# Geographic neighbour attention and history attention, giving sigmoid cosine scores per user

A Trainium2 kernel in Tile, and a series of changes to it. Each change is traced through the code, then its result is given.

A node phase walks 23 × 17 tiles of 128 items in batches of two: indirect DMAs gather 32 neighbour rows per item, VectorE and ScalarE form two softmax attentions, and finished rows go to the DRAM tensors `table` (row sum plus 128 columns) and `ttab`. A user phase then walks 128 users per partition in 25 groups of four history items: four gathers fill an `h` slot, TensorE transposes the rows, VectorE multiplies by the transposed target, and TensorE with ScalarE computes the hidden layer and the scores in PSUM, 3 and 6 steps behind. After each user, `weights`, `exponents` and `ended` turn the scores into `num` and `den`, using the row sums collected in `hsum`. A last phase sums over all users with a matmul by `ones` and writes the sigmoid of a cosine. Tile derives every semaphore wait and slot release, while the manual schedules keep the listed engines in code order.

## The inputs

The reference program's inputs, by name, type and shape:

~~~text
r_history: int32 [16384, 100]
r_target: int32 [16384]
L0_rec_near_pois: int32 [50000, 32]
L0_rec_E_in: float32 [50001, 32]
L0_rec_E_out: float32 [50001, 32]
L0_rec_E_hist: float32 [50001, 64]
L0_rec_E_tgt: float32 [50001, 64]
L0_rec_W1: float32 [128, 128]
L0_rec_b1: float32 [128]
L0_rec_W2: float32 [1, 128]
~~~

## The kernel

This version passes the check below.

~~~python
import math
from contextlib import ExitStack
import concourse.bass as bass
import concourse.tile as tile
from concourse import mybir
from concourse.bass import ds
from concourse.masks import make_identity
from concourse._compat import with_exitstack
F32 = mybir.dt.float32
I32 = mybir.dt.int32
U8 = mybir.dt.uint8
E = mybir.EngineType
AF = mybir.ActivationFunctionType
ALU = mybir.AluOpType
AX = mybir.AxisListType
P = 128
ITEMS = 50001
K = 32
G = 32
DE = 64
D = 128
HID = 128
B = 16384
L = 100
EPS = 1e-8
NSUB = 17
NITER = -(-ITEMS // (P * NSUB))
ROWS = NITER * P * NSUB
UC = B // P
BSUB = 4
LG = 4
NG = L // LG
W = 1 + D
LAG = 3
M = 2
HBUF = 20
@with_exitstack
def kernel_body(
    ctx: ExitStack,
    tc: tile.TileContext,
    history: bass.AP,
    target: bass.AP,
    near: bass.AP,
    egeo: bass.AP,
    ehist: bass.AP,
    etgt: bass.AP,
    w1: bass.AP,
    b1: bass.AP,
    w2: bass.AP,
    out: bass.AP,
):
    nc = tc.nc
    const = ctx.enter_context(tc.tile_pool(name="const", bufs=1))
    dram = ctx.enter_context(tc.tile_pool(name="dram", bufs=1, space=bass.MemoryType.DRAM))
    table = dram.tile([ROWS, W], F32, name="table")
    ttab = dram.tile([ROWS, D], F32, name="ttab")
    ident = const.tile([P, P], F32, name="ident")
    make_identity(nc, ident)
    ones = const.tile([P, P], F32, name="ones")
    nc.vector.memset(ones, 1.0)
    b1_sb = const.tile([HID, 1], F32, name="b1_sb")
    nc.sync.dma_start(b1_sb, b1.rearrange("(h o) -> h o", o=1))
    w2_sb = const.tile([HID, 1], F32, name="w2_sb")
    nc.sync.dma_start(w2_sb, w2.rearrange("o h -> h o"))
    w1_sb = const.tile([HID, D], F32, name="w1_sb")
    nc.sync.dma_start(w1_sb, w1)
    w1T = const.tile([D, HID], F32, name="w1T")
    pick = const.tile([HID, NG, NG], F32, name="pick")
    nc.vector.memset(pick, 0.0)
    for g in range(NG):
        nc.vector.tensor_copy(pick[:, g, g : g + 1], w2_sb)
    with tc.tile_pool(name="wps", bufs=1, space=bass.MemoryType.PSUM) as wps:
        w1_ps = wps.tile([D, HID], F32, name="w1_ps")
        nc.tensor.transpose(w1_ps, w1_sb, ident)
        nc.vector.tensor_copy(w1T, w1_ps)
    scale = 1.0 / math.sqrt(G)
    near_v = near.rearrange("(i p j) k -> i p j k", p=P, j=NSUB)
    egeo_v = egeo.rearrange("(i p j) d -> i p j d", p=P, j=NSUB)
    ehist_v = ehist.rearrange("(i p j) d -> i p j d", p=P, j=NSUB)
    table_v = table.rearrange("(i p j) d -> i p j d", p=P, j=NSUB)
    ttab_v = ttab.rearrange("(i p j) d -> i p j d", p=P, j=NSUB)
    nc.scalar.dma_start(ttab[0 : ITEMS - 1, 0:DE], etgt[0 : ITEMS - 1, :])
    nc.scalar.dma_start(ttab[ITEMS - 1 : ITEMS, 0:DE], etgt[ITEMS - 1 : ITEMS, :])
    with (
        tc.manual_schedule(engines={E.Activation, E.DVE, E.SP}),
        tc.tile_pool(name="n_in", bufs=2) as n_in,
        tc.tile_pool(name="n_v", bufs=4) as n_v,
        tc.tile_pool(name="n_p", bufs=1) as n_p,
        tc.tile_pool(name="n_s", bufs=3) as n_s,
        tc.tile_pool(name="n_ps", bufs=2, space=bass.MemoryType.PSUM) as n_ps,
    ):
        its = {}
        subs = {}
        def load(it):
            nidx = n_in.tile([P, NSUB, K], I32, name="nidx")
            nc.sync.dma_start(nidx, near_v[it])
            own = n_in.tile([P, NSUB, 2 * G], F32, name="own")
            nc.sync.dma_start(own, egeo_v[it])
            row = n_in.tile([P, NSUB, W + G], F32, name="row")
            nc.sync.dma_start(row[:, :, 1 : 1 + DE], ehist_v[it])
            its[it] = (nidx, own, row)
        def gather(b):
            v = n_v.tile([P, M, K, 2, G], F32, name="v")
            subs[b]["v"] = v
            for m, s in enumerate(subs[b]["tiles"]):
                it, j = divmod(s, NSUB)
                if j == NSUB // 2 and it + 1 < NITER:
                    load(it + 1)
                nidx = its[it][0]
                for k in range(K):
                    nc.gpsimd.indirect_dma_start(
                        out=v[:, m, k].rearrange("p t d -> p (t d)"),
                        out_offset=None,
                        in_=egeo,
                        in_offset=bass.IndirectOffsetOnAxis(ap=nidx[:, j, k : k + 1], axis=0),
                    )
        def products(b):
            n = len(subs[b]["tiles"])
            v = subs[b]["v"][:, 0:n]
            own_ps = n_ps.tile([P, M, 1, 2 * G], F32, name="own_ps")
            for m, s in enumerate(subs[b]["tiles"]):
                it, j = divmod(s, NSUB)
                nc.scalar.copy(own_ps[:, m, 0, :], its[it][1][:, j, :])
            prod = n_p.tile([P, M, K, 2, G], F32, name="prod")
            nc.vector.tensor_tensor(
                prod[:, 0:n].rearrange("p m k t d -> p m k (t d)"),
                v.rearrange("p m k t d -> p m k (t d)"),
                own_ps[:, 0:n].to_broadcast([P, n, K, 2 * G]),
                ALU.mult,
            )
            sc = n_s.tile([P, M, 2, K], F32, name="sc")
            nc.vector.tensor_reduce(
                sc[:, 0:n].rearrange("p m t k -> p m k t"), prod[:, 0:n], AX.X, ALU.add
            )
            top = n_s.tile([P, M, 2], F32, name="top")
            nc.vector.tensor_reduce(top[:, 0:n], sc[:, 0:n], AX.X, ALU.max)
            nc.vector.tensor_scalar(top[:, 0:n], top[:, 0:n], -scale, None, ALU.mult)
            ex = n_ps.tile([P, M, 2, K], F32, name="ex")
            tot = n_s.tile([P, M, 2, 1], F32, name="tot")
            for m in range(n):
                for t in range(2):
                    nc.scalar.activation(
                        ex[:, m, t, :],
                        sc[:, m, t, :],
                        AF.Exp,
                        bias=top[:, m, t : t + 1],
                        scale=scale,
                        accum_out=tot[:, m, t, :],
                    )
            subs[b]["ex"] = (ex, tot)
        def attended(b):
            n = len(subs[b]["tiles"])
            ex, tot = subs[b]["ex"]
            wv = n_p.tile([P, M, 2, G, K], F32, name="wv")
            for m in range(n):
                for t in range(2):
                    nc.vector.tensor_tensor(
                        wv[:, m, t].rearrange("p d k -> p k d"),
                        subs[b]["v"][:, m, :, t, :],
                        ex[:, m, t, :].rearrange("p (k o) -> p k o", o=1).to_broadcast([P, K, G]),
                        ALU.mult,
                    )
            nc.vector.reciprocal(tot[:, 0:n], tot[:, 0:n])
            att = n_s.tile([P, M, 2, G], F32, name="att")
            nc.vector.tensor_reduce(att[:, 0:n], wv[:, 0:n], AX.X, ALU.add)
            for m, s in enumerate(subs[b]["tiles"]):
                it, j = divmod(s, NSUB)
                nc.vector.tensor_tensor(
                    its[it][2][:, j, 1 + DE : W].rearrange("p (t d) -> p t d", t=2),
                    att[:, m],
                    tot[:, m].to_broadcast([P, 2, G]),
                    ALU.mult,
                )
        def finish(b):
            for s in subs.pop(b)["tiles"]:
                it, j = divmod(s, NSUB)
                row = its[it][2]
                if j == NSUB - 1 or (it == NITER - 1 and j == NSUB - 2):
                    j0 = NSUB - 1 if it == NITER - 1 and j == NSUB - 1 else 0
                    js = slice(j0, j + 1)
                    nc.scalar.copy(row[:, js, W : W + G], row[:, js, 1 + DE : 1 + DE + G])
                    nc.vector.tensor_reduce(row[:, js, 0], row[:, js, 1:W], AX.X, ALU.add)
                    nc.scalar.dma_start(
                        ttab_v[it][:, js, DE:D], row[:, js, 1 + DE + G : W + G]
                    )
                    nc.scalar.dma_start(table_v[it][:, js, :], row[:, js, 0:W])
                if j == NSUB - 1:
                    del its[it]
        NT = NITER * NSUB
        batches = [range(s, min(s + M, NT)) for s in range(0, NT, M)]
        load(0)
        for b in range(len(batches) + 3):
            if b < len(batches):
                subs[b] = {"tiles": batches[b]}
                gather(b)
            if 0 <= b - 2 < len(batches):
                attended(b - 2)
            if 0 <= b - 1 < len(batches):
                products(b - 1)
            if 0 <= b - 3:
                finish(b - 3)
    num = const.tile([P, UC], F32, name="num")
    den = const.tile([P, UC], F32, name="den")
    tsum = const.tile([P, UC], F32, name="tsum")
    tsq = const.tile([P, UC], F32, name="tsq")
    hist_v = history.rearrange("(p i j) l -> i p j l", p=P, j=BSUB)
    tidx = const.tile([P, UC], I32, name="tidx")
    nc.scalar.dma_start(tidx, target.rearrange("(p c) -> p c", p=P))
    tidf = const.tile([P, UC], F32, name="tidf")
    nc.vector.tensor_copy(tidf, tidx)
    with (
        tc.manual_schedule(engines={E.PE, E.Activation, E.DVE, E.SP, E.Pool}),
        tc.tile_pool(name="u_in", bufs=4) as u_in,
        tc.tile_pool(name="u_t", bufs=3) as u_t,
        tc.tile_pool(name="u_h", bufs=HBUF) as u_h,
        tc.tile_pool(name="u_x", bufs=6) as u_x,
        tc.tile_pool(name="u_z", bufs=6) as u_z,
        tc.tile_pool(name="u_s", bufs=3) as u_s,
        tc.tile_pool(name="ps_t", bufs=3, space=bass.MemoryType.PSUM) as ps_t,
        tc.tile_pool(name="ps_z", bufs=3, space=bass.MemoryType.PSUM) as ps_z,
        tc.tile_pool(name="ps_s", bufs=2, space=bass.MemoryType.PSUM) as ps_s,
    ):
        users, hists = {}, {}
        rows, hT, xT, z = {}, {}, {}, {}
        def history_of(i):
            hists[i] = u_in.tile([P, BSUB, L], I32, name="hidx")
            nc.sync.dma_start(hists[i], hist_v[i])
        def target_rows(c):
            t = u_t.tile([P, D], F32, name="t")
            nc.gpsimd.indirect_dma_start(
                out=t,
                out_offset=None,
                in_=ttab[0:ITEMS, :],
                in_offset=bass.IndirectOffsetOnAxis(ap=tidx[:, c : c + 1], axis=0),
            )
            users[c] = {"t": t, "hidx": hists[c // BSUB][:, c % BSUB, :]}
        def target_work(c):
            u = users[c]
            t = u["t"]
            tT_ps = ps_t.tile([P, LG, P], F32, name="hT_ps")
            nc.tensor.transpose(tT_ps[:, 0, :], t, ident)
            tT = u_t.tile([D, 1, P], F32, name="tT")
            nc.vector.tensor_copy(tT[:, 0, :], tT_ps[:, 0, :])
            u["tT"] = tT
            nc.vector.tensor_reduce(tsum[:, c : c + 1], t, AX.X, ALU.add)
            junk = u_t.tile([P, D], F32, name="junk")
            nc.scalar.activation(junk, t, AF.Square, accum_out=tsq[:, c : c + 1])
            keep = u_s.tile([P, L], F32, name="keep")
            idf = u_s.tile([P, L], F32, name="idf")
            nc.vector.tensor_copy(idf, u["hidx"])
            nc.vector.tensor_scalar(keep, idf, 0.0, None, ALU.not_equal)
            nc.vector.scalar_tensor_tensor(
                keep, idf, tidf[:, c : c + 1], keep, ALU.not_equal, ALU.mult
            )
            u["keep"] = keep
            u["hsum"] = u_s.tile([P, L], F32, name="hsum")
        def gather(s):
            c, g = divmod(s, NG)
            rows[s] = u_h.tile([P, LG, W], F32, name="h")
            for q in range(LG):
                l = g * LG + q
                nc.gpsimd.indirect_dma_start(
                    out=rows[s][:, q, :],
                    out_offset=None,
                    in_=table,
                    in_offset=bass.IndirectOffsetOnAxis(
                        ap=users[c]["hidx"][:, l : l + 1], axis=0
                    ),
                )
        def turn(s):
            c, g = divmod(s, NG)
            hT[s] = ps_t.tile([P, LG, P], F32, name="hT_ps")
            for q in range(LG):
                nc.tensor.transpose(hT[s][:, q, :], rows[s][:, q, 1:W], ident)
        def times_target(s):
            c, g = divmod(s, NG)
            xT[s] = u_x.tile([D, LG, P], F32, name="xT")
            nc.vector.tensor_tensor(
                xT[s], hT.pop(s), users[c]["tT"].to_broadcast([D, LG, P]), ALU.mult
            )
        def sums(s):
            c, g = divmod(s, NG)
            nc.vector.tensor_copy(
                users[c]["hsum"][:, g * LG : (g + 1) * LG],
                rows.pop(s)[:, :, 0:1].rearrange("p q o -> p (q o)"),
            )
        def hidden(s):
            z_ps = ps_z.tile([HID, LG, P], F32, name="z_ps")
            nc.tensor.matmul(z_ps, w1T, xT.pop(s), start=True, stop=True)
            z[s] = u_z.tile([HID, LG, P], F32, name="z")
            nc.scalar.activation(z[s], z_ps, AF.Relu, bias=b1_sb)
        def scored(s):
            c, g = divmod(s, NG)
            if g == 0:
                users[c]["bank"] = ps_s.tile([NG, LG, P], F32, name="bank")
            nc.tensor.matmul(
                users[c]["bank"], pick[:, g, :], z.pop(s), start=g == 0, stop=g == NG - 1
            )
        def weights(c):
            flat = u_t.tile([NG, LG, P], F32, name="flat")
            nc.scalar.copy(flat, users[c].pop("bank"))
            users[c]["flat"] = flat
        def exponents(c):
            flat = users[c].pop("flat")
            score = ps_t.tile([P, LG, P], F32, name="hT_ps")
            for q in range(LG):
                nc.tensor.transpose(score[:, q, 0:NG], flat[:, q, :], ident[0:NG, 0:NG])
            users[c]["ea"] = u_s.tile([P, L], F32, name="ea")
            nc.scalar.activation(
                users[c]["ea"].rearrange("p (g q) -> p q g", q=LG), score[:, :, 0:NG], AF.Exp
            )
        def ended(c):
            u = users.pop(c)
            ea = u["ea"]
            nc.vector.tensor_tensor(ea, ea, u["keep"], ALU.mult)
            nc.vector.tensor_reduce(den[:, c : c + 1], ea, AX.X, ALU.add)
            nc.vector.tensor_tensor(ea, ea, u["hsum"], ALU.mult)
            nc.vector.tensor_reduce(num[:, c : c + 1], ea, AX.X, ALU.add)
        last = UC * NG
        history_of(0)
        history_of(1)
        target_rows(0)
        target_work(0)
        for s in range(last + 2 * LAG + 6):
            c, g = divmod(s, NG)
            if s < last:
                if g == 0 and c % BSUB == 2 and 0 < c // BSUB and c // BSUB + 1 < UC // BSUB:
                    history_of(c // BSUB + 1)
                if g == 5 and c + 1 < UC:
                    target_rows(c + 1)
                gather(s)
                turn(s)
                sums(s)
                times_target(s)
            if 0 <= s - LAG < last:
                hidden(s - LAG)
            if 0 <= s - 2 * LAG < last:
                scored(s - 2 * LAG)
            if s < last and g == 15 and c + 1 < UC:
                target_work(c + 1)
            done, left = divmod(s - 2 * LAG - NG, NG)
            if 0 <= done < UC and left == 0:
                weights(done)
            if 0 <= done < UC and left == 1:
                exponents(done)
            if 0 <= done < UC and left == 4:
                ended(done)
    with (
        tc.tile_pool(name="f_s", bufs=1) as f_s,
        tc.tile_pool(name="f_p", bufs=1, space=bass.MemoryType.PSUM) as f_p,
    ):
        root = f_s.tile([P, UC], F32, name="root")
        nc.scalar.activation(root, den, AF.Sqrt)
        part = f_s.tile([P, UC], F32, name="part")
        nc.vector.reciprocal(root, root)
        nc.vector.tensor_tensor(part, num, root, ALU.mult)
        psum1 = f_s.tile([P, 1], F32, name="psum1")
        nc.vector.tensor_reduce(psum1, part, AX.X, ALU.add)
        s_ps = f_p.tile([P, 1], F32, name="s_ps")
        nc.tensor.matmul(s_ps, ones, psum1, start=True, stop=True)
        s = f_s.tile([P, 1], F32, name="s")
        nc.vector.tensor_copy(s, s_ps)
        n1 = f_s.tile([P, 1], F32, name="n1")
        nc.vector.tensor_tensor(n1, s, s, ALU.mult)
        nc.vector.tensor_scalar(n1, n1, float(D), EPS * EPS, ALU.mult, ALU.max)
        nc.scalar.activation(n1, n1, AF.Sqrt)
        n2 = f_s.tile([P, UC], F32, name="n2")
        nc.vector.tensor_scalar(n2, tsq, EPS * EPS, None, ALU.max)
        nc.scalar.activation(n2, n2, AF.Sqrt)
        nc.vector.tensor_scalar(n2, n2, n1, None, ALU.mult)
        pred = f_s.tile([P, UC], F32, name="pred")
        nc.vector.tensor_scalar(pred, tsum, s, None, ALU.mult)
        nc.vector.reciprocal(n2, n2)
        nc.vector.tensor_tensor(pred, pred, n2, ALU.mult)
        res = f_s.tile([P, UC], F32, name="res")
        nc.scalar.activation(res, pred, AF.Sigmoid)
        nc.sync.dma_start(out.rearrange("(p c) -> p c", p=P), res)
def kernel(
    r_history,
    r_target,
    L0_rec_near_pois,
    L0_rec_E_in,
    L0_rec_E_out,
    L0_rec_E_hist,
    L0_rec_E_tgt,
    L0_rec_W1,
    L0_rec_b1,
    L0_rec_W2,
):
    import numpy as _np
    import concourse.bacc as _bacc
    import concourse.tile as _tile
    from concourse import mybir as _mybir
    from concourse.bass_utils import run_bass_kernel_spmd as _run
    near = _np.asarray(L0_rec_near_pois)
    pad = _np.full((ROWS - near.shape[0], K), ITEMS - 1, dtype=near.dtype)
    egeo = _np.zeros((ROWS, 2 * G), dtype=_np.asarray(L0_rec_E_in).dtype)
    egeo[:ITEMS, :G] = L0_rec_E_in
    egeo[:ITEMS, G:] = L0_rec_E_out
    ehist = _np.zeros((ROWS, DE), dtype=_np.asarray(L0_rec_E_hist).dtype)
    ehist[:ITEMS] = L0_rec_E_hist
    given = {
        "history": r_history,
        "target": r_target,
        "near": _np.concatenate([near, pad], axis=0),
        "egeo": egeo,
        "ehist": ehist,
        "etgt": L0_rec_E_tgt,
        "w1": L0_rec_W1,
        "b1": L0_rec_b1,
        "w2": L0_rec_W2,
    }
    nc = _bacc.Bacc("TRN2", target_bir_lowering=False, num_devices=1)
    arrays, args = {}, []
    for name, a in given.items():
        a = _np.ascontiguousarray(a)
        arrays[f"in_{name}_dram"] = a
        args.append(
            nc.dram_tensor(
                f"in_{name}_dram", a.shape, _mybir.dt.from_np(a.dtype), kind="ExternalInput"
            ).ap()
        )
    args.append(nc.dram_tensor("out_0_dram", (B,), F32, kind="ExternalOutput").ap())
    with _tile.TileContext(nc) as tc:
        kernel_body(tc, *args)
    r = _run(nc, [arrays], core_ids=[0])
    return r.results[0]["out_0_dram"]
~~~

## The check

Each version is built for the chip and then run in the instruction-level simulator with its race detector on. The run must end, and the outputs must be finite and agree with the reference within bounds. A version can fail by a data race (a PSUM bank conflict among them), a semaphore race, a deadlock, NaN or inf, wrong values, a read of memory that it has not written, or a refusal by the build. The simulator fills memory that was never written with NaN and refuses most reads of bytes that still belong to an earlier tile. Tile gives a tile its slot at its first write; tiles of one tag take their slots in the order in which the code first writes them, while other ready work may be reordered; a deadlock over slots is found when the kernel is built.

## Change 1, to the kernel above

~~~diff
--- before.py
+++ after.py
@@ -221,7 +221,7 @@
         tc.tile_pool(name="ps_s", bufs=2, space=bass.MemoryType.PSUM) as ps_s,
     ):
         users, hists = {}, {}
-        rows, hT, xT, z = {}, {}, {}, {}
+        rows, got, hT, xT, z = {}, {}, {}, {}, {}
         def history_of(i):
             hists[i] = u_in.tile([P, BSUB, L], I32, name="hidx")
             nc.sync.dma_start(hists[i], hist_v[i])
@@ -257,15 +257,18 @@
         def gather(s):
             c, g = divmod(s, NG)
             rows[s] = u_h.tile([P, LG, W], F32, name="h")
+            got[s] = []
             for q in range(LG):
                 l = g * LG + q
-                nc.gpsimd.indirect_dma_start(
-                    out=rows[s][:, q, :],
-                    out_offset=None,
-                    in_=table,
-                    in_offset=bass.IndirectOffsetOnAxis(
-                        ap=users[c]["hidx"][:, l : l + 1], axis=0
-                    ),
+                got[s].append(
+                    nc.gpsimd.indirect_dma_start(
+                        out=rows[s][:, q, :],
+                        out_offset=None,
+                        in_=table,
+                        in_offset=bass.IndirectOffsetOnAxis(
+                            ap=users[c]["hidx"][:, l : l + 1], axis=0
+                        ),
+                    )
                 )
         def turn(s):
             c, g = divmod(s, NG)
@@ -278,9 +281,7 @@
             nc.vector.tensor_tensor(
                 xT[s], hT.pop(s), users[c]["tT"].to_broadcast([D, LG, P]), ALU.mult
             )
-        def sums(s):
-            c, g = divmod(s, NG)
-            nc.vector.tensor_copy(
+            copy = nc.vector.tensor_copy(
                 users[c]["hsum"][:, g * LG : (g + 1) * LG],
                 rows.pop(s)[:, :, 0:1].rearrange("p q o -> p (q o)"),
             )
@@ -330,7 +331,6 @@
                     target_rows(c + 1)
                 gather(s)
                 turn(s)
-                sums(s)
                 times_target(s)
             if 0 <= s - LAG < last:
                 hidden(s - LAG)
~~~

The change moves the `hsum` copy out of `sums` to the end of `times_target`, after the multiply into `xT`, and collects the gather instructions in `got`. Two things are to be checked: whether each `h` slot is read by both `turn` and the copy before a later `gather` refills it, and whether VectorE's new fixed order lets the multiply, the copy and the transposes all proceed.

`turn(s)` reads `rows[s][:, q, 1:W]` with four transposes, and `times_target(s)` now ends with `copy = nc.vector.tensor_copy(`, which reads column 0 of the same four rows through `rows.pop(s)[:, :, 0:1]`. All five reads are traced before `gather(s + 20)`, and `HBUF` is 20. The release of an `h` tile depends on every accessor, so the refill waits for the transposes and for the copy. `rows.pop(s)` removes a dictionary entry only, and no later line indexes `rows[s]`.

VectorE's order is multiply(s), copy(s), multiply(s + 1). The multiply waits for the transposes of s, which wait for `gather(s)` and one of three `hT_ps` slots, freed by earlier multiplies, `tT` copies or `Exp` activations. Its `xT` slot is freed by `hidden` three steps on, so four of six are held. The copy waits for the same gathers and writes `hsum`, whose 25 pieces precede `ended(c)`. Every wait points back in code order, so no circle forms.

Verdict: it passes the check.

Result: the version passed the check.

## Change 2, to the kernel above

~~~diff
--- before.py
+++ after.py
@@ -8,7 +8,7 @@
 from concourse._compat import with_exitstack
 F32 = mybir.dt.float32
 I32 = mybir.dt.int32
-U8 = mybir.dt.uint8
+U16 = mybir.dt.uint16
 E = mybir.EngineType
 AF = mybir.ActivationFunctionType
 ALU = mybir.AluOpType
@@ -30,8 +30,8 @@
 BSUB = 4
 LG = 4
 NG = L // LG
-W = 1 + D
-LAG = 3
+W = D + 1
+LS = 4
 M = 2
 HBUF = 20
 @with_exitstack
@@ -96,9 +96,10 @@
             nc.sync.dma_start(nidx, near_v[it])
             own = n_in.tile([P, NSUB, 2 * G], F32, name="own")
             nc.sync.dma_start(own, egeo_v[it])
-            row = n_in.tile([P, NSUB, W + G], F32, name="row")
-            nc.sync.dma_start(row[:, :, 1 : 1 + DE], ehist_v[it])
-            its[it] = (nidx, own, row)
+            row = n_in.tile([P, NSUB, D + G], F32, name="row")
+            nc.sync.dma_start(row[:, :, 0:DE], ehist_v[it])
+            half = n_in.tile([P, NSUB, W], F32, name="half")
+            its[it] = (nidx, own, row, half)
         def gather(b):
             v = n_v.tile([P, M, K, 2, G], F32, name="v")
             subs[b]["v"] = v
@@ -166,7 +167,7 @@
             for m, s in enumerate(subs[b]["tiles"]):
                 it, j = divmod(s, NSUB)
                 nc.vector.tensor_tensor(
-                    its[it][2][:, j, 1 + DE : W].rearrange("p (t d) -> p t d", t=2),
+                    its[it][2][:, j, DE:D].rearrange("p (t d) -> p t d", t=2),
                     att[:, m],
                     tot[:, m].to_broadcast([P, 2, G]),
                     ALU.mult,
@@ -174,16 +175,21 @@
         def finish(b):
             for s in subs.pop(b)["tiles"]:
                 it, j = divmod(s, NSUB)
-                row = its[it][2]
+                row, half = its[it][2:]
                 if j == NSUB - 1 or (it == NITER - 1 and j == NSUB - 2):
                     j0 = NSUB - 1 if it == NITER - 1 and j == NSUB - 1 else 0
                     js = slice(j0, j + 1)
-                    nc.scalar.copy(row[:, js, W : W + G], row[:, js, 1 + DE : 1 + DE + G])
-                    nc.vector.tensor_reduce(row[:, js, 0], row[:, js, 1:W], AX.X, ALU.add)
-                    nc.scalar.dma_start(
-                        ttab_v[it][:, js, DE:D], row[:, js, 1 + DE + G : W + G]
-                    )
-                    nc.scalar.dma_start(table_v[it][:, js, :], row[:, js, 0:W])
+                    nc.scalar.copy(row[:, js, D : D + G], row[:, js, DE : DE + G])
+                    nc.vector.tensor_reduce(half[:, js, D], row[:, js, 0:D], AX.X, ALU.add)
+                    for b2 in range(2):
+                        nc.vector.tensor_copy(
+                            half[:, js, b2 * DE : b2 * DE + DE].bitcast(U16),
+                            row[:, js, 0:D].bitcast(U16).rearrange(
+                                "p j (d b) -> p j b d", b=2
+                            )[:, :, b2, :],
+                        )
+                    nc.scalar.dma_start(ttab_v[it][:, js, DE:D], row[:, js, DE + G : D + G])
+                    nc.scalar.dma_start(table_v[it][:, js, :], half[:, js, :])
                 if j == NSUB - 1:
                     del its[it]
         NT = NITER * NSUB
@@ -213,15 +219,16 @@
         tc.tile_pool(name="u_in", bufs=4) as u_in,
         tc.tile_pool(name="u_t", bufs=3) as u_t,
         tc.tile_pool(name="u_h", bufs=HBUF) as u_h,
-        tc.tile_pool(name="u_x", bufs=6) as u_x,
+        tc.tile_pool(name="u_b", bufs=4) as u_b,
+        tc.tile_pool(name="u_x", bufs=8) as u_x,
         tc.tile_pool(name="u_z", bufs=6) as u_z,
         tc.tile_pool(name="u_s", bufs=3) as u_s,
-        tc.tile_pool(name="ps_t", bufs=3, space=bass.MemoryType.PSUM) as ps_t,
-        tc.tile_pool(name="ps_z", bufs=3, space=bass.MemoryType.PSUM) as ps_z,
+        tc.tile_pool(name="ps_t", bufs=1, space=bass.MemoryType.PSUM) as ps_t,
+        tc.tile_pool(name="ps_z", bufs=5, space=bass.MemoryType.PSUM) as ps_z,
         tc.tile_pool(name="ps_s", bufs=2, space=bass.MemoryType.PSUM) as ps_s,
     ):
         users, hists = {}, {}
-        rows, hT, xT, z = {}, {}, {}, {}
+        rows, halves, xT, z = {}, {}, {}, {}
         def history_of(i):
             hists[i] = u_in.tile([P, BSUB, L], I32, name="hidx")
             nc.sync.dma_start(hists[i], hist_v[i])
@@ -268,21 +275,26 @@
                     ),
                 )
         def turn(s):
-            c, g = divmod(s, NG)
-            hT[s] = ps_t.tile([P, LG, P], F32, name="hT_ps")
+            halves[s] = u_b.tile([P, LG, 2, P], U16, name="hb")
             for q in range(LG):
-                nc.tensor.transpose(hT[s][:, q, :], rows[s][:, q, 1:W], ident)
-        def times_target(s):
-            c, g = divmod(s, NG)
-            xT[s] = u_x.tile([D, LG, P], F32, name="xT")
-            nc.vector.tensor_tensor(
-                xT[s], hT.pop(s), users[c]["tT"].to_broadcast([D, LG, P]), ALU.mult
-            )
+                nc.sync.dma_start_transpose(
+                    out=halves[s][:, q], in_=rows[s][:, q, 0:D].bitcast(U16)
+                )
         def sums(s):
             c, g = divmod(s, NG)
             nc.vector.tensor_copy(
                 users[c]["hsum"][:, g * LG : (g + 1) * LG],
-                rows.pop(s)[:, :, 0:1].rearrange("p q o -> p (q o)"),
+                rows.pop(s)[:, :, D : D + 1].rearrange("p q o -> p (q o)"),
+            )
+        def times_target(s):
+            c, g = divmod(s, NG)
+            xT[s] = u_x.tile([D, LG, P], F32, name="xT")
+            nc.vector.tensor_copy(
+                xT[s].bitcast(U16).rearrange("p q (u b) -> p q u b", b=2),
+                halves.pop(s).rearrange("p q b u -> p q u b"),
+            )
+            nc.vector.tensor_tensor(
+                xT[s], xT[s], users[c]["tT"].to_broadcast([D, LG, P]), ALU.mult
             )
         def hidden(s):
             z_ps = ps_z.tile([HID, LG, P], F32, name="z_ps")
@@ -321,7 +333,7 @@
         history_of(1)
         target_rows(0)
         target_work(0)
-        for s in range(last + 2 * LAG + 6):
+        for s in range(last + LS + 6):
             c, g = divmod(s, NG)
             if s < last:
                 if g == 0 and c % BSUB == 2 and 0 < c // BSUB and c // BSUB + 1 < UC // BSUB:
@@ -332,13 +344,12 @@
                 turn(s)
                 sums(s)
                 times_target(s)
-            if 0 <= s - LAG < last:
-                hidden(s - LAG)
-            if 0 <= s - 2 * LAG < last:
-                scored(s - 2 * LAG)
+                hidden(s)
+            if 0 <= s - LS < last:
+                scored(s - LS)
             if s < last and g == 15 and c + 1 < UC:
                 target_work(c + 1)
-            done, left = divmod(s - 2 * LAG - NG, NG)
+            done, left = divmod(s - LS - NG, NG)
             if 0 <= done < UC and left == 0:
                 weights(done)
             if 0 <= done < UC and left == 1:
~~~

The change stores `table` rows as 16-bit planes and replaces TensorE's history transposes with `dma_start_transpose`, reallotting PSUM and the lag. Two things are to be checked: whether the planes packed in `half` return through `rows` and `halves` to the right words of `xT`, with operands the transpose accepts, and whether one `ps_t` slot and four `u_b` slots suffice for the fixed engine orders.

`half` is declared `n_in.tile([P, NSUB, W], F32, name="half")`. The `b2` loop writes it through `.bitcast(U16)`: columns 0 to 63 take the low 16 bits of a row's 128 floats, two to a word, and columns 64 to 127 the high halves; the `tensor_reduce` before it writes the sum to column 128. Read as F32, a low-plane word has as its exponent field bits 7 to 14 of an odd element's low mantissa half. All eight are ones in one word of 256 for spread mantissas, so 17 × 128 × 64 = 139,264 low words hold several hundred NaN patterns.

`nc.scalar.dma_start(table_v[it][:, js, :], half[:, js, :])` reads those words as F32 in the node phase, before any transpose DMA, and the check meets the NaN there. The DMA copies F32 to F32 without a cast, so the packing itself loses no bits. The run stops there, so the transposes are not reached, and whether their sources, which start 516 bytes apart, would be accepted stays open.

The slots are not what decides: `ps_t`, `ps_z` and `ps_s` take 1 + 5 + 2 = 8 banks, and each `hb` tile is read by `times_target` in its own step.

Verdict: it produces NaN or inf.

Result: the version produced NaN or inf.

~~~text
NonfiniteError: half_135 has 551 nan elements, 0.19629217966256268%
~~~

## Change 3, on top of change 1

~~~diff
--- before.py
+++ after.py
@@ -59,28 +59,38 @@
     ones = const.tile([P, P], F32, name="ones")
     nc.vector.memset(ones, 1.0)
     b1_sb = const.tile([HID, 1], F32, name="b1_sb")
-    nc.sync.dma_start(b1_sb, b1.rearrange("(h o) -> h o", o=1))
     w2_sb = const.tile([HID, 1], F32, name="w2_sb")
-    nc.sync.dma_start(w2_sb, w2.rearrange("o h -> h o"))
     w1_sb = const.tile([HID, D], F32, name="w1_sb")
-    nc.sync.dma_start(w1_sb, w1)
     w1T = const.tile([D, HID], F32, name="w1T")
     pick = const.tile([HID, NG, NG], F32, name="pick")
-    nc.vector.memset(pick, 0.0)
-    for g in range(NG):
-        nc.vector.tensor_copy(pick[:, g, g : g + 1], w2_sb)
-    with tc.tile_pool(name="wps", bufs=1, space=bass.MemoryType.PSUM) as wps:
-        w1_ps = wps.tile([D, HID], F32, name="w1_ps")
-        nc.tensor.transpose(w1_ps, w1_sb, ident)
-        nc.vector.tensor_copy(w1T, w1_ps)
     scale = 1.0 / math.sqrt(G)
     near_v = near.rearrange("(i p j) k -> i p j k", p=P, j=NSUB)
     egeo_v = egeo.rearrange("(i p j) d -> i p j d", p=P, j=NSUB)
     ehist_v = ehist.rearrange("(i p j) d -> i p j d", p=P, j=NSUB)
     table_v = table.rearrange("(i p j) d -> i p j d", p=P, j=NSUB)
     ttab_v = ttab.rearrange("(i p j) d -> i p j d", p=P, j=NSUB)
-    nc.scalar.dma_start(ttab[0 : ITEMS - 1, 0:DE], etgt[0 : ITEMS - 1, :])
-    nc.scalar.dma_start(ttab[ITEMS - 1 : ITEMS, 0:DE], etgt[ITEMS - 1 : ITEMS, :])
+    num = const.tile([P, UC], F32, name="num")
+    den = const.tile([P, UC], F32, name="den")
+    tsum = const.tile([P, UC], F32, name="tsum")
+    tsq = const.tile([P, UC], F32, name="tsq")
+    tidx = const.tile([P, UC], I32, name="tidx")
+    tidf = const.tile([P, UC], F32, name="tidf")
+    root = const.tile([P, UC], F32, name="root")
+    part = const.tile([P, UC], F32, name="part")
+    n2 = const.tile([P, UC], F32, name="n2")
+    pred = const.tile([P, UC], F32, name="pred")
+    res = const.tile([P, UC], F32, name="res")
+    psum1 = const.tile([P, 1], F32, name="psum1")
+    total = const.tile([P, 1], F32, name="total")
+    n1 = const.tile([P, 1], F32, name="n1")
+    hist_v = history.rearrange("(p i j) l -> i p j l", p=P, j=BSUB)
+    u_in = ctx.enter_context(tc.tile_pool(name="u_in", bufs=4))
+    u_t = ctx.enter_context(tc.tile_pool(name="u_t", bufs=3))
+    u_h = ctx.enter_context(tc.tile_pool(name="u_h", bufs=HBUF))
+    hists = {}
+    def history_of(i):
+        hists[i] = u_in.tile([P, BSUB, L], I32, name="hidx")
+        nc.sync.dma_start(hists[i], hist_v[i])
     with (
         tc.manual_schedule(engines={E.Activation, E.DVE, E.SP}),
         tc.tile_pool(name="n_in", bufs=2) as n_in,
@@ -180,7 +190,7 @@
                     js = slice(j0, j + 1)
                     nc.scalar.copy(row[:, js, W : W + G], row[:, js, 1 + DE : 1 + DE + G])
                     nc.vector.tensor_reduce(row[:, js, 0], row[:, js, 1:W], AX.X, ALU.add)
-                    nc.scalar.dma_start(
+                    nc.sync.dma_start(
                         ttab_v[it][:, js, DE:D], row[:, js, 1 + DE + G : W + G]
                     )
                     nc.scalar.dma_start(table_v[it][:, js, :], row[:, js, 0:W])
@@ -189,30 +199,33 @@
         NT = NITER * NSUB
         batches = [range(s, min(s + M, NT)) for s in range(0, NT, M)]
         load(0)
-        for b in range(len(batches) + 3):
+        nc.sync.dma_start(b1_sb, b1.rearrange("(h o) -> h o", o=1))
+        nc.sync.dma_start(w2_sb, w2.rearrange("o h -> h o"))
+        nc.sync.dma_start(w1_sb, w1)
+        nc.sync.dma_start(tidx, target.rearrange("(p c) -> p c", p=P))
+        history_of(0)
+        history_of(1)
+        for b in range(len(batches) + 2):
             if b < len(batches):
                 subs[b] = {"tiles": batches[b]}
                 gather(b)
+            if b == 1:
+                nc.scalar.dma_start(ttab[0 : ITEMS - 1, 0:DE], etgt[0 : ITEMS - 1, :])
+                nc.scalar.dma_start(ttab[ITEMS - 1 : ITEMS, 0:DE], etgt[ITEMS - 1 : ITEMS, :])
+                nc.vector.tensor_copy(tidf, tidx)
+                nc.vector.memset(pick, 0.0)
+                for g in range(NG):
+                    nc.vector.tensor_copy(pick[:, g, g : g + 1], w2_sb)
+                w1_ps = n_ps.tile([D, HID], F32, name="w1_ps")
+                nc.tensor.transpose(w1_ps, w1_sb, ident)
+                nc.vector.tensor_copy(w1T, w1_ps)
             if 0 <= b - 2 < len(batches):
                 attended(b - 2)
+                finish(b - 2)
             if 0 <= b - 1 < len(batches):
                 products(b - 1)
-            if 0 <= b - 3:
-                finish(b - 3)
-    num = const.tile([P, UC], F32, name="num")
-    den = const.tile([P, UC], F32, name="den")
-    tsum = const.tile([P, UC], F32, name="tsum")
-    tsq = const.tile([P, UC], F32, name="tsq")
-    hist_v = history.rearrange("(p i j) l -> i p j l", p=P, j=BSUB)
-    tidx = const.tile([P, UC], I32, name="tidx")
-    nc.scalar.dma_start(tidx, target.rearrange("(p c) -> p c", p=P))
-    tidf = const.tile([P, UC], F32, name="tidf")
-    nc.vector.tensor_copy(tidf, tidx)
     with (
         tc.manual_schedule(engines={E.PE, E.Activation, E.DVE, E.SP, E.Pool}),
-        tc.tile_pool(name="u_in", bufs=4) as u_in,
-        tc.tile_pool(name="u_t", bufs=3) as u_t,
-        tc.tile_pool(name="u_h", bufs=HBUF) as u_h,
         tc.tile_pool(name="u_x", bufs=6) as u_x,
         tc.tile_pool(name="u_z", bufs=6) as u_z,
         tc.tile_pool(name="u_s", bufs=3) as u_s,
@@ -220,11 +233,8 @@
         tc.tile_pool(name="ps_z", bufs=3, space=bass.MemoryType.PSUM) as ps_z,
         tc.tile_pool(name="ps_s", bufs=2, space=bass.MemoryType.PSUM) as ps_s,
     ):
-        users, hists = {}, {}
+        users = {}
         rows, got, hT, xT, z = {}, {}, {}, {}, {}
-        def history_of(i):
-            hists[i] = u_in.tile([P, BSUB, L], I32, name="hidx")
-            nc.sync.dma_start(hists[i], hist_v[i])
         def target_rows(c):
             t = u_t.tile([P, D], F32, name="t")
             nc.gpsimd.indirect_dma_start(
@@ -285,6 +295,8 @@
                 users[c]["hsum"][:, g * LG : (g + 1) * LG],
                 rows.pop(s)[:, :, 0:1].rearrange("p q o -> p (q o)"),
             )
+            for one in got.pop(s):
+                tc.declare_no_dep(copy.ins, one.ins, reason="TensorE has read the row")
         def hidden(s):
             z_ps = ps_z.tile([HID, LG, P], F32, name="z_ps")
             nc.tensor.matmul(z_ps, w1T, xT.pop(s), start=True, stop=True)
@@ -318,8 +330,6 @@
             nc.vector.tensor_tensor(ea, ea, u["hsum"], ALU.mult)
             nc.vector.tensor_reduce(num[:, c : c + 1], ea, AX.X, ALU.add)
         last = UC * NG
-        history_of(0)
-        history_of(1)
         target_rows(0)
         target_work(0)
         for s in range(last + 2 * LAG + 6):
~~~

The change moves setup loads into the node phase, opens three user pools early, finishes batches one step sooner, and drops the tracked dependency of the `hsum` copy on its gathers. Two things are to be checked: whether the copy still runs after the gathers that fill column 0 of `h`, and whether the early `u_in`, `u_t` and `u_h` fit in SBUF beside the node pools.

Each gather writes `rows[s][:, q, :]`, all 129 words, and transpose q reads columns 1 to 128 of that row, so it waits for the gather's completion, column 0 included. The multiply reads all four transposes through `hT.pop(s)`, and the copy stands right behind it in VectorE's fixed order. The Trainium skill ("PSUM — Partial Sum Buffer") states that VectorE's queue is strict FIFO. The copy therefore starts after the four gathers although `declare_no_dep` drops the direct edges.

Per partition, padded to 32 bytes, `n_in` takes 2 × 17,504, `n_v` 4 × 16,384, `n_p` 2 × 16,384 and `n_s` 3 × 1,088, together 136,576. `u_in`, `u_t` and `u_h` take 4 × 1,600, 3 × 3,584 and 20 × 2,080, together 58,752. `const` takes at most 10,368. The sum, 205,696, is under the usable bytes, about 208 KiB (the Trainium skill, "SBUF — State Buffer").

`n_ps` holds three tags twice, six banks of eight. `finish(b - 2)` follows `attended(b - 2)`, so `range(len(batches) + 2)` finishes all 196 batches.

Verdict: it passes the check.

Result: the version passed the check.

## Change 4, on top of change 3

~~~diff
--- before.py
+++ after.py
@@ -356,33 +356,25 @@
             if 0 <= done < UC and left == 4:
                 ended(done)
     with (
-        tc.tile_pool(name="f_s", bufs=1) as f_s,
+        tc.manual_schedule(engines={E.PE, E.Activation, E.DVE, E.SP, E.Pool}),
         tc.tile_pool(name="f_p", bufs=1, space=bass.MemoryType.PSUM) as f_p,
     ):
-        root = f_s.tile([P, UC], F32, name="root")
         nc.scalar.activation(root, den, AF.Sqrt)
-        part = f_s.tile([P, UC], F32, name="part")
+        nc.vector.tensor_scalar(n2, tsq, EPS * EPS, None, ALU.max)
+        nc.scalar.activation(n2, n2, AF.Sqrt)
         nc.vector.reciprocal(root, root)
         nc.vector.tensor_tensor(part, num, root, ALU.mult)
-        psum1 = f_s.tile([P, 1], F32, name="psum1")
         nc.vector.tensor_reduce(psum1, part, AX.X, ALU.add)
         s_ps = f_p.tile([P, 1], F32, name="s_ps")
         nc.tensor.matmul(s_ps, ones, psum1, start=True, stop=True)
-        s = f_s.tile([P, 1], F32, name="s")
-        nc.vector.tensor_copy(s, s_ps)
-        n1 = f_s.tile([P, 1], F32, name="n1")
-        nc.vector.tensor_tensor(n1, s, s, ALU.mult)
+        nc.vector.tensor_copy(total, s_ps)
+        nc.vector.tensor_tensor(n1, total, total, ALU.mult)
         nc.vector.tensor_scalar(n1, n1, float(D), EPS * EPS, ALU.mult, ALU.max)
         nc.scalar.activation(n1, n1, AF.Sqrt)
-        n2 = f_s.tile([P, UC], F32, name="n2")
-        nc.vector.tensor_scalar(n2, tsq, EPS * EPS, None, ALU.max)
-        nc.scalar.activation(n2, n2, AF.Sqrt)
+        nc.vector.tensor_scalar(pred, tsum, total, None, ALU.mult)
         nc.vector.tensor_scalar(n2, n2, n1, None, ALU.mult)
-        pred = f_s.tile([P, UC], F32, name="pred")
-        nc.vector.tensor_scalar(pred, tsum, s, None, ALU.mult)
         nc.vector.reciprocal(n2, n2)
         nc.vector.tensor_tensor(pred, pred, n2, ALU.mult)
-        res = f_s.tile([P, UC], F32, name="res")
         nc.scalar.activation(res, pred, AF.Sigmoid)
         nc.sync.dma_start(out.rearrange("(p c) -> p c", p=P), res)
 def kernel(
~~~

The change puts the final phase under a manual schedule, takes its tiles from `const` instead of `f_s`, and computes the square root of `tsq` earlier. Two things are to be checked: whether the in-place steps on `n2` and `root` keep their order across ScalarE and VectorE, and whether `s_ps` gets a bank whose earlier tiles have been released.

ScalarE's fixed order is the square root of `den` into `root`, then of `n2`, then of `n1`, then the `Sigmoid`. VectorE begins with `nc.vector.tensor_scalar(n2, tsq, EPS * EPS, None, ALU.max)` and `nc.vector.reciprocal(root, root)`. ScalarE's second step reads VectorE's first, and VectorE's second reads ScalarE's first; Tile records both and places the waits. `nc.vector.tensor_scalar(n2, n2, n1, None, ALU.mult)` reads both tiles, so it waits for both square roots, and `reciprocal(n2, n2)` and the product into `pred` follow it. Each wait names an earlier line, so the two fixed orders cannot block each other, and `n2` holds the same value although it is computed earlier.

`ps_t`, `ps_z` and `ps_s` hold 3 + 3 + 2 = 8 banks, and `f_p` opens after their block closes. The tile last in any bank is released by its own readers: a multiply, a `tT` copy, a `Relu`, a `flat` copy or an `Exp`. All are traced earlier and none reads a final tile. The matmul into `s_ps` therefore obtains a released bank.

Verdict: it passes the check.

Result: the version passed the check.

## Change 5, on top of change 3

~~~diff
--- before.py
+++ after.py
@@ -295,8 +295,6 @@
                 users[c]["hsum"][:, g * LG : (g + 1) * LG],
                 rows.pop(s)[:, :, 0:1].rearrange("p q o -> p (q o)"),
             )
-            for one in got.pop(s):
-                tc.declare_no_dep(copy.ins, one.ins, reason="TensorE has read the row")
         def hidden(s):
             z_ps = ps_z.tile([HID, LG, P], F32, name="z_ps")
             nc.tensor.matmul(z_ps, w1T, xT.pop(s), start=True, stop=True)
@@ -330,6 +328,8 @@
             nc.vector.tensor_tensor(ea, ea, u["hsum"], ALU.mult)
             nc.vector.tensor_reduce(num[:, c : c + 1], ea, AX.X, ALU.add)
         last = UC * NG
+        history_of(0)
+        history_of(1)
         target_rows(0)
         target_work(0)
         for s in range(last + 2 * LAG + 6):
@@ -356,33 +356,25 @@
             if 0 <= done < UC and left == 4:
                 ended(done)
     with (
-        tc.tile_pool(name="f_s", bufs=1) as f_s,
+        tc.manual_schedule(engines={E.PE, E.Activation, E.DVE, E.SP, E.Pool}),
         tc.tile_pool(name="f_p", bufs=1, space=bass.MemoryType.PSUM) as f_p,
     ):
-        root = f_s.tile([P, UC], F32, name="root")
         nc.scalar.activation(root, den, AF.Sqrt)
-        part = f_s.tile([P, UC], F32, name="part")
+        nc.vector.tensor_scalar(n2, tsq, EPS * EPS, None, ALU.max)
+        nc.scalar.activation(n2, n2, AF.Sqrt)
         nc.vector.reciprocal(root, root)
         nc.vector.tensor_tensor(part, num, root, ALU.mult)
-        psum1 = f_s.tile([P, 1], F32, name="psum1")
         nc.vector.tensor_reduce(psum1, part, AX.X, ALU.add)
         s_ps = f_p.tile([P, 1], F32, name="s_ps")
         nc.tensor.matmul(s_ps, ones, psum1, start=True, stop=True)
-        s = f_s.tile([P, 1], F32, name="s")
-        nc.vector.tensor_copy(s, s_ps)
-        n1 = f_s.tile([P, 1], F32, name="n1")
-        nc.vector.tensor_tensor(n1, s, s, ALU.mult)
+        nc.vector.tensor_copy(total, s_ps)
+        nc.vector.tensor_tensor(n1, total, total, ALU.mult)
         nc.vector.tensor_scalar(n1, n1, float(D), EPS * EPS, ALU.mult, ALU.max)
         nc.scalar.activation(n1, n1, AF.Sqrt)
-        n2 = f_s.tile([P, UC], F32, name="n2")
-        nc.vector.tensor_scalar(n2, tsq, EPS * EPS, None, ALU.max)
-        nc.scalar.activation(n2, n2, AF.Sqrt)
+        nc.vector.tensor_scalar(pred, tsum, total, None, ALU.mult)
         nc.vector.tensor_scalar(n2, n2, n1, None, ALU.mult)
-        pred = f_s.tile([P, UC], F32, name="pred")
-        nc.vector.tensor_scalar(pred, tsum, s, None, ALU.mult)
         nc.vector.reciprocal(n2, n2)
         nc.vector.tensor_tensor(pred, pred, n2, ALU.mult)
-        res = f_s.tile([P, UC], F32, name="res")
         nc.scalar.activation(res, pred, AF.Sigmoid)
         nc.sync.dma_start(out.rearrange("(p c) -> p c", p=P), res)
 def kernel(
~~~

The change removes the `declare_no_dep` loop, calls `history_of(0)` and `history_of(1)` again before the user loop, and reorders the final phase under a manual schedule. Two things are to be checked: whether the four slots of `u_in` serve the repeated `hidx` tiles and every later `history_of`, and whether the in-place steps on `n2` and `root` stay ordered across engines.

The node phase writes two `hidx` tiles and the repeated calls write two more, which fill the four `u_in` slots; `hists[0]` and `hists[1]` then name the second pair. The first pair has no reader, so its release needs only its own DMAs. `history_of(2)` at c = 6 and `history_of(3)` at c = 10 take those two slots. For i of 4 and above, `history_of(i)` is traced at c = 4i − 2 and takes the slot of block i − 4, last read for user 4i − 13, eleven users back. Block i is first read by `target_work(4i)`, traced at c = 4i − 1. The four slots suffice, and the `hsum` copy waits directly on its four gathers.

ScalarE's final order is `root`, `n2`, `n1`, `Sigmoid`. Its root of `n2` waits for VectorE's clamp of `tsq`, VectorE's `reciprocal(root, root)` waits for ScalarE's first step, and the multiply of `n2` by `n1` waits for both square roots. Every wait points to an earlier line, so the in-place steps stay ordered without a circle.

Verdict: it passes the check.

Result: the version passed the check.

## Change 6, on top of change 3

~~~diff
--- before.py
+++ after.py
@@ -59,10 +59,20 @@
     ones = const.tile([P, P], F32, name="ones")
     nc.vector.memset(ones, 1.0)
     b1_sb = const.tile([HID, 1], F32, name="b1_sb")
+    nc.sync.dma_start(b1_sb, b1.rearrange("(h o) -> h o", o=1))
     w2_sb = const.tile([HID, 1], F32, name="w2_sb")
+    nc.sync.dma_start(w2_sb, w2.rearrange("o h -> h o"))
     w1_sb = const.tile([HID, D], F32, name="w1_sb")
+    nc.sync.dma_start(w1_sb, w1)
     w1T = const.tile([D, HID], F32, name="w1T")
     pick = const.tile([HID, NG, NG], F32, name="pick")
+    nc.vector.memset(pick, 0.0)
+    for g in range(NG):
+        nc.vector.tensor_copy(pick[:, g, g : g + 1], w2_sb)
+    with tc.tile_pool(name="wps", bufs=1, space=bass.MemoryType.PSUM) as wps:
+        w1_ps = wps.tile([D, HID], F32, name="w1_ps")
+        nc.tensor.transpose(w1_ps, w1_sb, ident)
+        nc.vector.tensor_copy(w1T, w1_ps)
     scale = 1.0 / math.sqrt(G)
     near_v = near.rearrange("(i p j) k -> i p j k", p=P, j=NSUB)
     egeo_v = egeo.rearrange("(i p j) d -> i p j d", p=P, j=NSUB)
@@ -356,33 +366,25 @@
             if 0 <= done < UC and left == 4:
                 ended(done)
     with (
-        tc.tile_pool(name="f_s", bufs=1) as f_s,
+        tc.manual_schedule(engines={E.PE, E.Activation, E.DVE, E.SP, E.Pool}),
         tc.tile_pool(name="f_p", bufs=1, space=bass.MemoryType.PSUM) as f_p,
     ):
-        root = f_s.tile([P, UC], F32, name="root")
         nc.scalar.activation(root, den, AF.Sqrt)
-        part = f_s.tile([P, UC], F32, name="part")
+        nc.vector.tensor_scalar(n2, tsq, EPS * EPS, None, ALU.max)
+        nc.scalar.activation(n2, n2, AF.Sqrt)
         nc.vector.reciprocal(root, root)
         nc.vector.tensor_tensor(part, num, root, ALU.mult)
-        psum1 = f_s.tile([P, 1], F32, name="psum1")
         nc.vector.tensor_reduce(psum1, part, AX.X, ALU.add)
         s_ps = f_p.tile([P, 1], F32, name="s_ps")
         nc.tensor.matmul(s_ps, ones, psum1, start=True, stop=True)
-        s = f_s.tile([P, 1], F32, name="s")
-        nc.vector.tensor_copy(s, s_ps)
-        n1 = f_s.tile([P, 1], F32, name="n1")
-        nc.vector.tensor_tensor(n1, s, s, ALU.mult)
+        nc.vector.tensor_copy(total, s_ps)
+        nc.vector.tensor_tensor(n1, total, total, ALU.mult)
         nc.vector.tensor_scalar(n1, n1, float(D), EPS * EPS, ALU.mult, ALU.max)
         nc.scalar.activation(n1, n1, AF.Sqrt)
-        n2 = f_s.tile([P, UC], F32, name="n2")
-        nc.vector.tensor_scalar(n2, tsq, EPS * EPS, None, ALU.max)
-        nc.scalar.activation(n2, n2, AF.Sqrt)
+        nc.vector.tensor_scalar(pred, tsum, total, None, ALU.mult)
         nc.vector.tensor_scalar(n2, n2, n1, None, ALU.mult)
-        pred = f_s.tile([P, UC], F32, name="pred")
-        nc.vector.tensor_scalar(pred, tsum, s, None, ALU.mult)
         nc.vector.reciprocal(n2, n2)
         nc.vector.tensor_tensor(pred, pred, n2, ALU.mult)
-        res = f_s.tile([P, UC], F32, name="res")
         nc.scalar.activation(res, pred, AF.Sigmoid)
         nc.sync.dma_start(out.rearrange("(p c) -> p c", p=P), res)
 def kernel(
~~~

The change adds the weight loads, `pick` and `w1T` setup ahead of the node phase while the later copies remain, and reorders the final phase under a manual schedule. Two things are to be checked: whether the second writes of `w1_sb`, `w2_sb`, `pick` and `w1T` are ordered after the first ones and their reads, and whether the bank of `wps` is released before `n_ps` uses it.

The added lines load `b1_sb`, `w2_sb` and `w1_sb`, fill `pick` with a memset and 25 copies, and bring the transposed `w1_sb` into `w1T`. After `load(0)` three DMAs write the same `const` tiles again. Tile makes the second load of `w1_sb` wait for the first transpose, that of `w2_sb` for the 25 copies, and that of `b1_sb` for its first DMA. At `b == 1` the second memset, copies, transpose and `w1T` copy are tracked against the first writes and the second loads. `hidden` and `scored` read only afterwards, and both writings carry the same values.

`wps` is one bank, and its `with` block closes before `n_ps` opens with three tags of two, six banks. An `n_ps` tile in that bank waits for the first `w1_ps`, released by its copy into `w1T`. That copy needs only `w1_sb` and `ident`, nothing of the node phase, so the wait ends.

In the final phase, each cross-engine wait on `root`, `n2` and `n1` names an earlier line.

Verdict: it passes the check.

Result: the version passed the check.

## Change 7, on top of change 1

~~~diff
--- before.py
+++ after.py
@@ -285,6 +285,8 @@
                 users[c]["hsum"][:, g * LG : (g + 1) * LG],
                 rows.pop(s)[:, :, 0:1].rearrange("p q o -> p (q o)"),
             )
+            for one in got.pop(s):
+                tc.declare_no_dep(copy.ins, one.ins, reason="TensorE has read the row")
         def hidden(s):
             z_ps = ps_z.tile([HID, LG, P], F32, name="z_ps")
             nc.tensor.matmul(z_ps, w1T, xT.pop(s), start=True, stop=True)
~~~

The change calls `declare_no_dep` between the `hsum` copy and each of the group's gathers held in `got`. Two things are to be checked: whether the preceding multiply on VectorE, through the transposes in `turn`, orders the copy after all four gathers, and whether a later `gather` that reuses the `h` slot still waits for the copy.

The four gathers of group s write `rows[s][:, q, :]`, 129 words per row, so column 0 and columns 1 to 128 arrive by the same DMA. Transpose q reads columns 1 to 128 and waits for that DMA's semaphore; the Trainium skill ("DMA: Bandwidth & Descriptors") states that the full increment of 16 means all data has landed. The multiply reads the whole of `hT.pop(s)` and so waits for all four transposes. The copy is the next VectorE instruction under the manual schedule, and that queue is strict FIFO. It reads column 0 after all four gathers, with the direct edges removed by `declare_no_dep`.

`got.pop(s)` holds exactly the four instructions appended by `gather(s)`, so only edges between this copy and the writers of its own tile are dropped. `gather(s + 20)` is in another list entry. It takes the slot through the release of tile s, which depends on all accessors of that tile, the copy and the four transposes included. The refill cannot overtake the read of column 0.

Verdict: it passes the check.

Result: the version passed the check.

## Change 8, to the kernel above

~~~diff
--- before.py
+++ after.py
@@ -79,8 +79,28 @@
     ehist_v = ehist.rearrange("(i p j) d -> i p j d", p=P, j=NSUB)
     table_v = table.rearrange("(i p j) d -> i p j d", p=P, j=NSUB)
     ttab_v = ttab.rearrange("(i p j) d -> i p j d", p=P, j=NSUB)
-    nc.scalar.dma_start(ttab[0 : ITEMS - 1, 0:DE], etgt[0 : ITEMS - 1, :])
-    nc.scalar.dma_start(ttab[ITEMS - 1 : ITEMS, 0:DE], etgt[ITEMS - 1 : ITEMS, :])
+    num = const.tile([P, UC], F32, name="num")
+    den = const.tile([P, UC], F32, name="den")
+    tsum = const.tile([P, UC], F32, name="tsum")
+    tsq = const.tile([P, UC], F32, name="tsq")
+    tidx = const.tile([P, UC], I32, name="tidx")
+    tidf = const.tile([P, UC], F32, name="tidf")
+    root = const.tile([P, UC], F32, name="root")
+    part = const.tile([P, UC], F32, name="part")
+    n2 = const.tile([P, UC], F32, name="n2")
+    pred = const.tile([P, UC], F32, name="pred")
+    res = const.tile([P, UC], F32, name="res")
+    psum1 = const.tile([P, 1], F32, name="psum1")
+    total = const.tile([P, 1], F32, name="total")
+    n1 = const.tile([P, 1], F32, name="n1")
+    hist_v = history.rearrange("(p i j) l -> i p j l", p=P, j=BSUB)
+    u_in = ctx.enter_context(tc.tile_pool(name="u_in", bufs=4))
+    u_t = ctx.enter_context(tc.tile_pool(name="u_t", bufs=3))
+    u_h = ctx.enter_context(tc.tile_pool(name="u_h", bufs=HBUF))
+    hists = {}
+    def history_of(i):
+        hists[i] = u_in.tile([P, BSUB, L], I32, name="hidx")
+        nc.sync.dma_start(hists[i], hist_v[i])
     with (
         tc.manual_schedule(engines={E.Activation, E.DVE, E.SP}),
         tc.tile_pool(name="n_in", bufs=2) as n_in,
~~~

The change removes the two copies of `etgt` into `ttab` and declares the user and final tiles, three user pools and `history_of` before the node phase. Two things are to be checked: whether all columns of `ttab` that `target_rows` gathers have been written, and whether the early tiles and pools can coexist with the later declarations of the same names.

The kernel fills `ttab` from two sources. `finish` writes `ttab_v[it][:, js, DE:D]`, columns 64 to 127, for every row. Columns 0 to 63 were written by the two `nc.scalar.dma_start(ttab[...` copies from `etgt`, and the diff deletes both. No remaining line reads `etgt` or writes `ttab[:, 0:DE]`, so 64 of the 128 words of every row keep the simulator's NaN fill. `target_rows(0)` is called ahead of the user loop and is the phase's first Pool instruction. Its gather takes whole rows of `in_=ttab[0:ITEMS, :]` for 128 targets, so half of what it moves is NaN. On a chip those words would be whatever DRAM held, and `tsum`, `tsq` and `tT` would all be wrong.

The early declarations do no damage. Their tiles are never written, so they take no slot, and the later lines rebind `num`, `u_in`, `hists` and `history_of` before any use. Even with both sets of user pools open, 2 × 58,752 bytes plus the other user pools and `const` stay below 208 KiB.

Verdict: it produces NaN or inf.

Result: the version produced NaN or inf.

~~~text
NonfiniteError: ttab_61 has 8192 nan elements, 50% of the runs that the gather moves
~~~
